# Layer 0 attention: the negative half of the ELU moves from the Vector engine to the Scalar engine, and the Vector step is reordered

A Trainium2 kernel in raw Bass, reviewed for correctness before it was run.

## The reference

~~~python
import numpy as np
import jax
import jax.numpy as jnp
def _softmax(x, axis=-1):
    return jax.nn.softmax(x, axis=axis)
def _gelu(x):
    return jax.nn.gelu(x, approximate=True)
def _silu(x):
    return jax.nn.silu(x)
def _sigmoid(x):
    return jax.nn.sigmoid(x)
def _layernorm(x, axis=-1, eps=1e-05):
    m = jnp.mean(x, axis=axis, keepdims=True)
    v = jnp.var(x, axis=axis, keepdims=True)
    return (x - m) / jnp.sqrt(v + eps)
def _scatter_add(tgt, idx, src, axis=0):
    return tgt.at[idx].add(src)
def _segment_sum(src, seg, n):
    return jax.ops.segment_sum(src, seg, n)
kernel_name = 'mk_adj_ffn_d2_adj_r2_2837a0'
def setup_inputs(seed: int=0):
    np.random.seed(seed)
    _w = jnp.asarray
    def _rec_inputs():
        import jax
        import jax.numpy as jnp
        _gk = jax.random.key(seed)
        x = -0.0002928 + 1 * jax.random.normal(jax.random.fold_in(_gk, 1), (128, 128, 128), jnp.float32)
        _a = jax.random.bernoulli(jax.random.fold_in(_gk, 2), 0.03125, (128, 128))
        _a = jnp.logical_or(_a, jnp.swapaxes(_a, -1, -2))
        _a = jnp.logical_or(_a, jnp.eye(128, dtype=bool))
        adj = _a.astype(jnp.int32)
        return (x, adj)
    x, adj = _rec_inputs()
    def _L0_gnn_setup():
        import jax, jax.numpy as jnp
        import numpy as np
        NEG_BIG = -9000000000000000.0
        key = jax.random.key(seed)
        k1, k2, k3, k4 = jax.random.split(key, 4)
        bs, N, Fin, Fout = (8, 1024, 128, 128)
        x = jax.random.normal(k1, (bs, N, Fin), dtype=jnp.float32)
        adj = jax.random.randint(k2, (N, N), 0, 2, dtype=jnp.int32)
        W = jax.random.normal(k3, (Fin, Fout), dtype=jnp.float32) * (1.414 / np.sqrt(Fin))
        a = jax.random.normal(k4, (2 * Fout, 1), dtype=jnp.float32) * 0.1
        return {'x': x, 'adj': adj, 'W': W, 'a': a}
    _L0_gnn_all = _L0_gnn_setup()
    _L0_gnn_in = {k: v for k, v in _L0_gnn_all.items() if k in ('W', 'a')}
    del _L0_gnn_all
    def _L0_ffn_setup():
        import jax, jax.numpy as jnp
        import numpy as np
        D_MODEL = 128
        EXPERT_DIM = 256
        NUM_EXPERTS = 8
        TOP_K = 2
        SEQ_LEN = 1024
        BATCH = 2
        key = jax.random.key(seed)
        ks = jax.random.split(key, 8)
        s = 0.02
        x = jax.random.normal(ks[0], (SEQ_LEN, BATCH, D_MODEL), dtype=jnp.float32)
        Wg = jax.random.normal(ks[1], (D_MODEL, NUM_EXPERTS), dtype=jnp.float32) * s
        bg = jax.random.normal(ks[2], (NUM_EXPERTS,), dtype=jnp.float32) * s
        bias = jnp.zeros((NUM_EXPERTS,), dtype=jnp.float32)
        W1 = jax.random.normal(ks[3], (NUM_EXPERTS, D_MODEL, EXPERT_DIM), dtype=jnp.float32) * s
        b1 = jax.random.normal(ks[4], (NUM_EXPERTS, EXPERT_DIM), dtype=jnp.float32) * s
        W2 = jax.random.normal(ks[5], (NUM_EXPERTS, EXPERT_DIM, D_MODEL), dtype=jnp.float32) * s
        b2 = jax.random.normal(ks[6], (NUM_EXPERTS, D_MODEL), dtype=jnp.float32) * s
        return {'x': x, 'Wg': Wg, 'bg': bg, 'bias': bias, 'W1': W1, 'b1': b1, 'W2': W2, 'b2': b2}
    _L0_ffn_all = _L0_ffn_setup()
    _L0_ffn_in = {k: v for k, v in _L0_ffn_all.items() if k in ('Wg', 'bg', 'bias', 'W1', 'b1', 'W2', 'b2')}
    del _L0_ffn_all
    def _L1_gnn_setup():
        import jax, jax.numpy as jnp
        import numpy as np
        ALPHA = 0.2
        MASK_VAL = -9000000000000000.0
        key = jax.random.key(seed)
        k1, k2, k3, k4 = jax.random.split(key, 4)
        B, N, F = (8, 512, 128)
        H, OUT = (4, 128)
        hs = OUT // H
        x = jax.random.normal(k1, (B, N, F), dtype=jnp.float32)
        adj = jax.random.randint(k2, (N, N), 0, 2, dtype=jnp.int32)
        wb = float(np.sqrt(6.0 / (F + hs)))
        ab = float(np.sqrt(6.0 / (H + 2 * hs)))
        W = jax.random.uniform(k3, (H, F, hs), dtype=jnp.float32, minval=-wb, maxval=wb)
        a = jax.random.uniform(k4, (H, 2 * hs), dtype=jnp.float32, minval=-ab, maxval=ab)
        return {'x': x, 'adj': adj, 'W': W, 'a': a}
    _L1_gnn_all = _L1_gnn_setup()
    _L1_gnn_in = {k: v for k, v in _L1_gnn_all.items() if k in ('W', 'a')}
    del _L1_gnn_all
    def _L1_ffn_setup():
        import jax, jax.numpy as jnp
        import numpy as np
        B, T, D, H, E = (16, 2048, 128, 256, 8)
        key = jax.random.key(seed)
        ks = jax.random.split(key, 5)
        x = jax.random.normal(ks[0], (B, T, D), dtype=jnp.float32)
        gate_w = jax.random.normal(ks[1], (D, E), dtype=jnp.float32) * 0.02
        gate_b = jnp.zeros((E,), dtype=jnp.float32)
        W1 = jax.random.normal(ks[2], (E, D, H), dtype=jnp.float32) * 0.02
        b1 = jnp.zeros((E, H), dtype=jnp.float32)
        W2 = jax.random.normal(ks[3], (E, H, D), dtype=jnp.float32) * 0.02
        b2 = jnp.zeros((E, D), dtype=jnp.float32)
        return {'x': x, 'gate_w': gate_w, 'gate_b': gate_b, 'W1': W1, 'b1': b1, 'W2': W2, 'b2': b2}
    _L1_ffn_all = _L1_ffn_setup()
    _L1_ffn_in = {k: v for k, v in _L1_ffn_all.items() if k in ('gate_w', 'gate_b', 'W1', 'b1', 'W2', 'b2')}
    del _L1_ffn_all
    return {'x': x, 'adj': adj, 'L0_gnn_W': _L0_gnn_in['W'], 'L0_gnn_a': _L0_gnn_in['a'], 'L0_ffn_Wg': _L0_ffn_in['Wg'], 'L0_ffn_bg': _L0_ffn_in['bg'], 'L0_ffn_bias': _L0_ffn_in['bias'], 'L0_ffn_W1': _L0_ffn_in['W1'], 'L0_ffn_b1': _L0_ffn_in['b1'], 'L0_ffn_W2': _L0_ffn_in['W2'], 'L0_ffn_b2': _L0_ffn_in['b2'], 'L1_gnn_W': _L1_gnn_in['W'], 'L1_gnn_a': _L1_gnn_in['a'], 'L1_ffn_gate_w': _L1_ffn_in['gate_w'], 'L1_ffn_gate_b': _L1_ffn_in['gate_b'], 'L1_ffn_W1': _L1_ffn_in['W1'], 'L1_ffn_b1': _L1_ffn_in['b1'], 'L1_ffn_W2': _L1_ffn_in['W2'], 'L1_ffn_b2': _L1_ffn_in['b2']}
def reference(x, adj, L0_gnn_W, L0_gnn_a, L0_ffn_Wg, L0_ffn_bg, L0_ffn_bias, L0_ffn_W1, L0_ffn_b1, L0_ffn_W2, L0_ffn_b2, L1_gnn_W, L1_gnn_a, L1_ffn_gate_w, L1_ffn_gate_b, L1_ffn_W1, L1_ffn_b1, L1_ffn_W2, L1_ffn_b2):
    import jax
    import jax.numpy as jnp
    def _L0_gnn_ref(x, adj, W, a):
        import jax, jax.numpy as jnp
        import numpy as np
        NEG_BIG = -9000000000000000.0
        alpha = 0.2
        h = jnp.matmul(x, W)
        Fout = h.shape[-1]
        a1, a2 = (a[:Fout, 0], a[Fout:, 0])
        s1 = jnp.einsum('bnf,f->bn', h, a1)
        s2 = jnp.einsum('bnf,f->bn', h, a2)
        e = jax.nn.leaky_relu(s1[:, :, None] + s2[:, None, :], negative_slope=alpha)
        attention = jnp.where(adj[None, :, :] > 0, e, NEG_BIG)
        attention = jax.nn.softmax(attention, axis=-1)
        h_prime = jnp.matmul(attention, h)
        return jax.nn.elu(h_prime)
    def _L0_ffn_ref(x, Wg, bg, bias, W1, b1, W2, b2):
        import jax, jax.numpy as jnp
        import numpy as np
        D_MODEL = 128
        EXPERT_DIM = 256
        NUM_EXPERTS = 8
        TOP_K = 2
        SEQ_LEN = 1024
        BATCH = 2
        x_flat = x.reshape(-1, D_MODEL)
        gate_logits = x_flat @ Wg + bg + bias
        topk_vals, topk_idx = jax.lax.top_k(gate_logits, TOP_K)
        topk_w = jax.nn.softmax(topk_vals, axis=-1)
        combine = (jax.nn.one_hot(topk_idx, NUM_EXPERTS, dtype=x.dtype) * topk_w[..., None]).sum(axis=1)
        h = jax.nn.relu(jnp.einsum('td,edh->teh', x_flat, W1) + b1)
        y = jnp.einsum('teh,ehd->ted', h, W2) + b2
        out = jnp.einsum('ted,te->td', y, combine)
        return out.reshape(x.shape)
    def _L1_gnn_ref(x, adj, W, a):
        import jax, jax.numpy as jnp
        import numpy as np
        ALPHA = 0.2
        MASK_VAL = -9000000000000000.0
        B, N, _ = x.shape
        H, _, hs = W.shape
        Wh = jnp.einsum('bnf,hfd->bhnd', x, W)
        a1, a2 = (a[:, :hs], a[:, hs:])
        ei = jnp.einsum('bhnd,hd->bhn', Wh, a1)
        ej = jnp.einsum('bhnd,hd->bhn', Wh, a2)
        e = ei[:, :, :, None] + ej[:, :, None, :]
        e = jnp.where(e > 0, e, ALPHA * e)
        e = jnp.where(adj[None, None] > 0, e, MASK_VAL)
        att = jax.nn.softmax(e, axis=-1)
        h = jnp.einsum('bhij,bhjd->bhid', att, Wh)
        h = h.transpose(0, 2, 1, 3).reshape(B, N, H * hs)
        return jax.nn.elu(h)
    def _L1_ffn_ref(x, gate_w, gate_b, W1, b1, W2, b2):
        import jax, jax.numpy as jnp
        import numpy as np
        B, T, D, H, E = (16, 2048, 128, 256, 8)
        Bb, Tt, Dd = x.shape
        Ee = gate_w.shape[1]
        xf = x.reshape(-1, Dd)
        N = xf.shape[0]
        logits = xf @ gate_w + gate_b
        probs = jax.nn.softmax(logits, axis=-1)
        top2_vals, top2_idx = jax.lax.top_k(probs, 2)
        cw = jnp.zeros((N, Ee), dtype=xf.dtype).at[jnp.arange(N)[:, None], top2_idx].add(top2_vals)
        def step(acc, params):
            w1, bb1, w2, bb2, we = params
            h = jax.nn.gelu(xf @ w1 + bb1, approximate=False)
            y = h @ w2 + bb2
            return (acc + we[:, None] * y, None)
        out, _ = jax.lax.scan(step, jnp.zeros_like(xf), (W1, b1, W2, b2, cw.T))
        return out.reshape(Bb, Tt, Dd)
    x = x + _L0_gnn_ref(_layernorm(x, axis=-1), adj, L0_gnn_W, L0_gnn_a)
    x = x + _L0_ffn_ref(_layernorm(x, axis=-1), L0_ffn_Wg, L0_ffn_bg, L0_ffn_bias, L0_ffn_W1, L0_ffn_b1, L0_ffn_W2, L0_ffn_b2)
    x = x + _L1_gnn_ref(_layernorm(x, axis=-1), adj, L1_gnn_W, L1_gnn_a)
    x = x + _L1_ffn_ref(_layernorm(x, axis=-1), L1_ffn_gate_w, L1_ffn_gate_b, L1_ffn_W1, L1_ffn_b1, L1_ffn_W2, L1_ffn_b2)
    return x
_drawn_inputs = setup_inputs
def setup_inputs(seed=0):
    import zlib
    import numpy as np
    out = dict(_drawn_inputs(seed))
    spreads = {'L0_ffn_bias': (0.0, 0.307),
     'L1_ffn_gate_b': (0.0, 0.782),
     'L1_ffn_b1': (0.0, 0.8),
     'L1_ffn_b2': (0.0, 0.433)}
    factors = {'L0_ffn_bg': 8.0,
     'L0_ffn_b1': 8.0,
     'L0_ffn_b2': 4.044,
     'L1_ffn_gate_w': 3.319,
     'L1_ffn_W1': 8.0,
     'L1_ffn_W2': 7.519}
    for name, (base, spread) in spreads.items():
        noise = np.random.default_rng([zlib.crc32(name.encode()), seed]).standard_normal(out[name].shape)
        drawn = base * np.exp(spread * noise) if base else spread * noise
        out[name] = jnp.asarray(drawn.astype(out[name].dtype))
    for name, factor in factors.items():
        out[name] = (out[name] * factor).astype(out[name].dtype)
    return out
~~~

## The kernel before

This version passed the check below.

Parts that the change does not touch are left out, as marked.

~~~python
from contextlib import ExitStack
import concourse.bass as bass
from concourse import mybir
F32 = mybir.dt.float32
BF16 = mybir.dt.bfloat16
I32 = mybir.dt.int32
U32 = mybir.dt.uint32
ALU = mybir.AluOpType
ACT = mybir.ActivationFunctionType
AX_X = mybir.AxisListType.X
P = 128
QG = 4
TQ = 8
RQ = 4
NE = 8
HID = 256
PAIRS = [(a, b) for a in range(NE) for b in range(a + 1, NE)]
NPAIR = len(PAIRS)
ROW = P + 5
SECOND = HID + 2
LAST = SECOND + HID
PACK = LAST + P // 2
EPS = 1e-5
ALPHA = 0.2
MASKED = -9.0e15
NEVER = -3.0e38
def build_program(nc, x, adj, gnn_w, gnn_a, gate_w, gate_b, w1, b1, w2, b2, consts, out):
    NG = x.shape[0]
    NQ = NG // QG
    NB = NQ // RQ
    RG = QG * RQ
    NT = NG + NPAIR - 1
    CAP = NG * P + P
    HEADS = (1, gnn_w[1].shape[0])
    MOMENTS = NQ + 5
    SPLIT_LINKS = 5
    N_CONSTS = 7 + len(gate_b) + 2 * HEADS[1]
    ROUTE_LINKS, PLACE_LINKS, PLAN_LINKS, PACK_LINKS = 24, 3, 21, 8
    TB = 2 * P
    assert NT <= TB and NB >= 4 and P % HEADS[1] == 0
    rows_dram = nc.dram_tensor("rows_by_pair", (NPAIR * CAP + P, ROW), F32).ap()
    between = nc.dram_tensor("between_blocks", (NG, P, P), F32).ap()
    with ExitStack() as ctx:
        def sb(name, shape, dt=F32):
            return ctx.enter_context(nc.sbuf_tensor(name, shape, dt))
        def sem(name):
            return ctx.enter_context(nc.semaphore(name))
        X = sb("X", [P, NG, ROW])
# ... lines 49 to 55 left out
        W = [sb(f"W{l}", [P, P]) for l in range(2)]
        WT = [sb(f"WT{l}", [P, P]) for l in range(2)]
        A = [sb(f"A{l}", [P, 2, HEADS[l]]) for l in range(2)]
# ... lines 59 to 86 left out
        rinv = sb("rinv", [P, QG * max(HEADS)])
        hp = two("hp", [P, QG * P])
        mn = two("mn", [P, QG * P])
        ex = two("ex", [P, QG * P])
        xn2 = two("xn2", [P, QG, P])
        xn2T = two("xn2T", [P, QG * P])
# ... lines 93 to 95 left out
        EX = sb("EX", [P, RG, NE])
# ... lines 97 to 142 left out
        bank = [ctx.enter_context(nc.psum_tensor(f"bank{k}", [P, 512], F32)) for k in range(8)]
        T_, H_, E_, PT_, O_, G_ = bank[0], bank[1], bank[2:4], bank[4], bank[5:7], bank[7]
        XT_, HH_, Y_ = bank[0:2], bank[2:6], bank[6:8]
# ... lines 146 to 154 left out
        pT_done, pT_copied, o_done = sem("pT_done"), sem("pT_copied"), sem("o_done")
        rinv_done, hp_done, mn_done, ex_done = sem("rinv_done"), sem("hp_done"), sem("mn_done"), sem("ex_done")
        pos_added, resid_done = sem("pos_added"), sem("resid_done")
        x2T_done, x2T_copied, logits_done, lg_done = sem("x2T_done"), sem("x2T_copied"), sem("logits_done"), sem("lg_done")
# ... lines 159 to 197 left out
        UNITS = (1, QG)
        BEHIND = (dict(scores=-1, leaky=0, exps=0, turn=1, mix=1), dict(scores=-1, leaky=1, exps=1, turn=2, mix=3))
# ... lines 200 to 280 left out
        def _(pool):
# ... lines 282 to 308 left out
            def deviations(l, t, lo, hi):
                n = l * MOMENTS + t + 1
                var = mv[t % RQ][:, lo:hi, :, 1].rearrange("p n g -> p (n g)")
                pool.wait_ge(moments, n)
                pool.tensor_scalar(var, var, EPS, None, ALU.add).then_inc(eps_added, 1)
                pool.wait_ge(eps_added, n)
                pool.tensor_tensor(var, var, neghalf[:, 0:(hi - lo) * QG], ALU.pow).then_inc(rstd, 1)
# ... lines 316 to 322 left out
            def row_moments(l, q, m):
# ... lines 324 to 329 left out
                pool.wait_ge(shifted, n)
                pool.tensor_scalar(shift2[q % 2][:, :], shift2[q % 2][:, :], -1.0, None,
                                   ALU.mult).then_inc(shift2_done, 1)
            def split_sums(q):
# ... lines 334 to 345 left out
            for l in range(2):
                for t in range(NQ + 15 + l):
# ... lines 348 to 358 left out
                    if 0 <= b < NB:
                        pool.wait_ge(slots_done, l * NB + b + 1)
                        for n in range(RG * b + QG * part, RG * b + QG * part + QG):
                            pool.indirect_dma_start(rows_dram,
                                                    bass.IndirectOffsetOnAxis(ap=idx_rows[l][:, n:n + 1], axis=0),
                                                    X[:, n, :], None).then_inc(scattered, 16)
                pool.wait_ge(table_done, l + 1)
                if l == 0:
# ... lines 367 to 375 left out
                def store_rows(t, j, b):
                    if there(t, 0, NT):
                        pool_held(yo_done, NT * l + t + 1)
                        pool.indirect_dma_start(result, bass.IndirectOffsetOnAxis(
                            ap=xs[j][:, ROW - 1:ROW].bitcast(U32), axis=0), yo[j % 4][:, :], None,
                            bounds_check=NG * P - 1, oob_is_err=False).then_inc(y_out[j % 4], 16)
                tile_steps(pool, store_rows, 0)
        @block.tensor
        def _(pe):
# ... lines 385 to 396 left out
            for l in range(2):
                H = HEADS[l]
# ... lines 399 to 410 left out
                def project(t, j):
                    if not there(t, 1, NQ):
                        return
                    G = l * NQ + t - 1
# ... lines 415 to 469 left out
                def mix(t, j, u0):
# ... lines 471 to 473 left out
                    G = l * NQ + q
                    k = ph % 2 if l == 0 else u % 2
                    if u == 0:
                        pe.wait_ge(h_copied, G + 1)
                        wait(pe, hp_done, G - 1)
                    pe.wait_ge(pT_copied, n + 1)
                    for i in range(4):
# ... lines 481 to 487 left out
                def transposes2(t, j):
                    if not there(t, 6, NQ):
                        return
                    if l:
                        pe.wait_ge(sums_copied, min(t, NQ) if isinstance(t, int) else t)
                    pe.wait_ge(xn2_ready, l * NQ + t - 5)
                    for g in range(QG):
                        mm = pe.transpose(T_[:, g * P:(g + 1) * P], xn2[j % 2][:, g, :], ident[:, :])
                    mm.then_inc(x2T_done, 1)
                def logits(t, j, B):
# ... lines 498 to 500 left out
                    G = l * NQ + t - lag
# ... lines 502 to 509 left out
                def ranks(t, j, B):
# ... lines 511 to 513 left out
                    pe.wait_ge(pc_done, l * NB + B - 2)
                    pe.wait_ge(lg_done, l * NQ + (min(t - 6, NQ) if isinstance(t, int) else t - 6))
                    pe.matmul(G_[:, 0:width], lower[:, :], pc[:, :], start=True, stop=False)
                    for s in range(1, RG + 1):
# ... lines 518 to 556 left out
                def tile(t, j, b):
                    T = NT * l + t
# ... lines 559 to 566 left out
                        for c in range(4):
                            mm = pe.matmul(HH_[k][:, c * P:(c + 1) * P],
                                           wst[k][:, c // 2, (c % 2) * P:(c % 2 + 1) * P], xsT[k % 2][:, :],
                                           start=True, stop=True)
                        mm.then_inc(hh_done, 1)
                    if there(t, 2, NT):
                        k = (j - 2) % 4
                        wait(pe, yo_done, T - 3)
                        pe.wait_ge(act_done, T - 1)
                        pe.matmul(Y_[k % 2][:, 0:2 * P], onesb[0:3, :], wst[k][0:3, :, LAST:PACK].bitcast(BF16),
                                  start=True, stop=False)
                        for e in range(2):
                            y = Y_[k % 2][:, e * P:(e + 1) * P]
                            for c in range(2):
                                mm = pe.matmul(y, hh[k % 2][:, 2 * e + c, :],
                                               wst[k][:, e, SECOND + c * P:SECOND + (c + 1) * P],
                                               start=False, stop=(e == c == 1))
                        mm.then_inc(y_done, 1)
                tile_steps(pe, tile, 2)
        @block.scalar
        def _(act):
            act.preload_act_table_set("exp_and_others")
            act.wait_ge(setup_pe, 1)
            for l in range(2):
                act.activation(WT[l][:, :], bank[l][:, 0:P], ACT.Copy).then_inc(setup_act, 1)
            act.wait_ge(setup_pe, 2)
            for c, repeated in enumerate((wa1, wa2)):
                act.activation(repeated[:, :], bank[2 + c][:, 0:P], ACT.Copy).then_inc(setup_act, 1)
            act.activation(wa[:, :], bank[4][:, 0:2 * HEADS[1]], ACT.Copy).then_inc(setup_act, 1)
            for l in range(2):
                H = HEADS[l]
                def copy_xT(t, j):
                    if there(t, 1, NQ):
                        act.wait_ge(xT_done, l * NQ + t)
                        act.activation(xnT[(j - 1) % 2][:, :], T_[:, :], ACT.Copy).then_inc(xT_copied, 1)
                def copy_sums(t, j):
                    if there(t, 1, NQ):
                        act.wait_ge(sums_done, t)
                        act.activation(sums[(j - 1) % 2][:, :, :].rearrange("p g c -> p (g c)"), T_[:, 0:QG * 2 * H],
                                       ACT.Copy).then_inc(sums_copied, 1)
                def copy_partsT(t, j):
                    if there(t, 2, NQ):
                        act.wait_ge(partsT_done, t - 1)
                        act.activation(partsT[j % 2][:, :], T_[:, 3 * P:4 * P].bitcast(BF16)[:, 0:P],
                                       ACT.Copy).then_inc(partsT_copied, 1)
                def copy_h(t, j):
                    if there(t, 1, NQ):
                        act.wait_ge(h_done, l * NQ + t)
                        act.activation(hsb[(j - 1) % 4][:, :], H_[:, :], ACT.Copy).then_inc(h_copied, 1)
                def rectify(t, j, u0):
                    q, ph, u, n, exists = unit(l, t, j, u0, None)
                    if exists:
                        k = ph % 2 if l == 0 else u % 2
                        act.wait_ge(max_done, n + 1)
                        act.activation(rel[k][:, :], E_[k][:, :], ACT.Relu, scale=1.0 - ALPHA).then_inc(rel_done, 1)
                def exps(t, j, u0):
                    q, ph, u, n, exists = unit(l, t, j, u0, "exps")
                    if exists:
                        k = ph % 2 if l == 0 else u % 2
                        act.wait_ge(e_done, n + 1)
                        for i in range(4):
                            ins = act.activation(ps[k][:, i * P:(i + 1) * P], es[k][:, i * P:(i + 1) * P], ACT.Exp,
                                                 bias=negm[ph if l == 0 else u][:, i:i + 1],
                                                 accum_out=rowsum[ph][:, 4 * u + i:4 * u + i + 1])
                        ins.then_inc(p_done, 1)
                def copy_pT(t, j, u0):
                    q, ph, u, n, exists = unit(l, t, j, u0, "turn")
                    if exists:
                        k = ph % 2 if l == 0 else u % 2
                        act.wait_ge(pT_done, n + 1)
                        act.activation(pT[k][:, :], PT_[:, :], ACT.Copy).then_inc(pT_copied, 1)
                def exp_neg(t, j):
                    if there(t, 4, NQ):
                        act.wait_ge(mn_done, l * NQ + t - 3)
                        act.activation(ex[j % 2][:, :], mn[j % 2][:, :], ACT.Exp).then_inc(ex_done, 1)
                def normalise2(t, j):
                    if there(t, 6, NQ):
                        k = j % 2
                        act.wait_ge(shift2_done, l * NQ + t - 5)
                        for g in range(QG):
                            ins = act.activation(xn2[k][:, g, :], graph(t - 6, g, 0, P), ACT.Identity,
                                                 bias=shift2[k][:, g:g + 1], scale=mv[(j - 1) % RQ][:, 1, g, 1:2])
                        ins.then_inc(xn2_ready, 1)
                def copy_x2T(t, j):
                    if there(t, 6, NQ):
                        act.wait_ge(x2T_done, l * NQ + t - 5)
                        act.activation(xn2T[j % 2][:, :], T_[:, :], ACT.Copy).then_inc(x2T_copied, 1)
                def exp_logits(t, j, B):
                    if j == 3 and there(t, 11, NQ):
                        act.wait_ge(lm_done, l * NB + B - 1)
                        act.activation(EX[:, :, :], lm[:, :, :], ACT.Exp).then_inc(EX_done, 1)
                def step(t, j, B):
                    if l == 0:
                        copy_pT(t, j, 0)
                        copy_xT(t, j)
                        rectify(t, j, 0)
                        normalise2(t, j)
                        exp_neg(t, j)
                        copy_h(t, j)
                        exps(t, j, 0)
                        copy_x2T(t, j)
                        exp_logits(t, j, B)
                    else:
                        late = later(l, t, j, B)
                        for u in range(4):
                            rectify(t, j, u)
                            exps(t, j, u)
                            copy_pT(t, j, u)
                            if u == 0:
                                copy_x2T(*late[0:2])
                            elif u == 1:
                                copy_xT(t, j)
                            elif u == 2:
                                exp_neg(*late[0:2])
                                copy_partsT(t, j)
                            else:
                                copy_sums(t, j)
                                copy_h(t, j)
                                exp_logits(*late)
                attention_steps(act, step, 8 + l)
                if l:
                    act.preload_act_table_set("gelu_and_others")
                act.wait_ge(plan, l * PLAN_LINKS + 1)
                zero_ends(act, range(1, NPAIR, 2))
                func = ACT.Gelu if l else ACT.Relu
                act.wait_ge(experts_in, 16 * 3 * NE * (l + 1))
                act.wait_ge(packed, (l + 1) * PACK_LINKS)
                act.wait_ge(table_done, l + 1)
                def tile(t, j, b):
                    T = NT * l + t
                    if there(t, 0, NT):
                        col = slice(t, t + 1) if isinstance(t, int) else bass.ds(t, 1)
                        expert = act.value_load(table[2:3, col], min_val=0, max_val=NE - 1)
                        act.activation(wst[j % 4][:, 1, :], experts[:, bass.ds(expert, 1), :].rearrange(
                            "p a c -> p (a c)"), ACT.Copy).then_inc(staged_upper, 1)
                        act.wait_ge(xsT_done, T + 1)
                        act.activation(xsT[j % 2][:, :], XT_[j % 2][:, 0:P], ACT.Copy).then_inc(xsT_copied, 1)
                    if there(t, 1, NT):
                        k = (j - 1) % 4
                        act.wait_ge(hh_done, T)
                        for c in range(4):
                            ins = act.activation(hh[k % 2][:, c, :], HH_[k][:, c * P:(c + 1) * P], func,
                                                 bias=wst[k][:, c // 2, HID + c % 2:HID + c % 2 + 1])
                        ins.then_inc(act_done, 1)
                tile_steps(act, tile, 1)
                if l == 0:
                    act.preload_act_table_set("exp_and_others")
        @block.vector
        def _(dve):
            def linker(s, before, links):
                done = [0]
                def run(ins):
                    done[0] += 1
                    assert done[0] <= links
                    ins.then_inc(s, 1)
                    dve.wait_ge(s, before + done[0])
                return run
            def held(s, value):
                dve.wait_ge(s, value)
                dve.sem_inc(absorbed, 1)
            dve.wait_ge(consts_in, 16 * N_CONSTS)
            dve.tensor_scalar(maskneg[:, :], adj_i[:, :], 0, MASKED, ALU.is_le, ALU.mult).then_inc(consts_dve, 1)
            dve.tensor_tensor(gbias[0][:, :], gb_in[:, 0, :], gb_in[:, 1, :], ALU.add).then_inc(consts_dve, 1)
            dve.tensor_copy(gbias[1][:, :], gb_in[:, 2, :]).then_inc(consts_dve, 1)
            dve.wait_ge(consts_pool, 4)
            for l in range(2):
                H = HEADS[l]
                def norm_moments(t, j, B):
                    back = 5 + l
                    norms = [(0, t)] * there(t, 0, NQ) + [(1, t - back)] * there(t, back, NQ)
                    if not norms:
                        return
                    if there(t, 0, NQ):
                        held(x_in[j], (B + (l * NB + 1)) * 16)
                    if there(t, back, NQ):
                        held(resid_done, l * NQ + t - back + 1)
                    for i, q in norms:
                        for g in range(QG):
                            ins = dve.bn_stats(st[j][:, i, g, :], graph(q, g, 0, P))
                    ins.then_inc(stats_done, 1)
                    held(stats_done, l * MOMENTS + t + 1)
                    for i, q in norms:
                        for g in range(QG):
                            ins = dve.bn_aggr(mv[j][:, i, g, :], st[j][:, i, g, :])
                    ins.then_inc(moments, 1)
                def maxima(t, j, u0):
                    q, ph, u, n, exists = unit(l, t, j, u0, None)
                    if not exists:
                        return
                    k = ph % 2 if l == 0 else u % 2
                    dve.wait_ge(s_done, n + 1)
                    dve.tensor_reduce(nmx[k][:, :], E_[k][:, :].rearrange("p (b c) -> p b c", b=4), AX_X, ALU.max,
                                      negate=True).then_inc(max_done, 1)
                def negated_leaky_max(t, j, u0):
                    q, ph, u, n, exists = unit(l, t, j, u0, None)
                    if not exists:
                        return
                    k = ph % 2 if l == 0 else u % 2
                    dve.wait_ge(max_done, n + 1)
                    dve.scalar_tensor_tensor(negm[ph if l == 0 else u][:, :], nmx[k][:, :], ALPHA, nmx[k][:, :],
                                             ALU.mult, ALU.min)
                def leaky(t, j, u0):
                    q, ph, u, n, exists = unit(l, t, j, u0, "leaky")
                    if not exists:
                        return
                    k = ph % 2 if l == 0 else u % 2
                    dve.wait_ge(rel_done, n + 1)
                    dve.scalar_tensor_tensor(es[k][:, :], E_[k][:, :], ALPHA, rel[k][:, :], ALU.mult,
                                             ALU.add).then_inc(e_done, 1)
                def invert_sums(t, j):
                    if not there(t, 4, NQ):
                        return
                    dve.wait_ge(o_done, t - 3 if l == 0 else NQ + (t - 3) * QG)
                    dve.reciprocal(rinv[:, 0:QG * H], rowsum[j][:, 0:QG * H]).then_inc(rinv_done, 1)
                def weigh(t, j):
                    if not there(t, 4, NQ):
                        return
                    G = l * NQ + t - 4
                    k = j % 2
                    dve.wait_ge(rinv_done, G + 1)
                    dve.tensor_tensor(hp[k][:, :].rearrange("p (b c) -> p b c", b=QG * H),
                                      O_[j % 2][:, :].rearrange("p (b c) -> p b c", b=QG * H),
                                      each(rinv[:, 0:QG * H], P // H), ALU.mult).then_inc(hp_done, 1)
                    dve.wait_ge(hp_done, G + 1)
                    dve.tensor_scalar(mn[k][:, :], hp[k][:, :], 0.0, None, ALU.min).then_inc(mn_done, 1)
                def add_positive(t, j):
                    if not there(t, 4, NQ):
                        return
                    k = j % 2
                    dve.wait_ge(mn_done, l * NQ + t - 3)
                    h3 = hp[k][:, :].rearrange("p (g d) -> p g d", g=QG)
                    dve.scalar_tensor_tensor(h3, h3, 0.0, xcols(t - 4, 0, P), ALU.max, ALU.add).then_inc(pos_added, 1)
                def residual(t, j):
                    if not there(t, 4, NQ):
                        return
                    G = l * NQ + t - 4
                    k = j % 2
                    h3 = hp[k][:, :].rearrange("p (g d) -> p g d", g=QG)
                    dve.wait_ge(pos_added, G + 1)
                    dve.wait_ge(ex_done, G + 1)
                    dve.scalar_tensor_tensor(xcols(t - 4, 0, P), ex[k][:, :].rearrange("p (g d) -> p g d", g=QG), -1.0,
                                             h3, ALU.add, ALU.add).then_inc(resid_done, 1)
                def take_logits(t, j):
                    if not there(t, 7, NQ):
                        return
                    ph = (j - 7) % 4
                    dve.wait_ge(logits_done, l * NQ + t - 6)
                    dve.tensor_tensor(lg[:, QG * ph:QG * ph + QG, :],
                                      G_[:, 480:480 + QG * NE].rearrange("p (g e) -> p g e", g=QG),
                                      along(gbias[l][:, :], QG), ALU.add).then_inc(lg_done, 1)
                def first_of(link, values, peak, onehot):
                    link(dve.tensor_tensor(eq[:, :, :], values, each(peak, NE), ALU.is_equal))
                    link(dve.tensor_tensor(eq[:, :, :], eq[:, :, :], along(revidx, RG), ALU.mult))
                    link(dve.tensor_reduce(c1[:, :], eq[:, :, :], AX_X, ALU.max))
                    link(dve.tensor_tensor(onehot, eq[:, :, :], each(c1[:, :], NE), ALU.is_equal))
                def choose(t, j, B):
                    V = dve
                    back = 2 if j >= 2 else 3
                    if not there(t, {2: 10, 3: 11, 0: 12, 1: 13}[j], NQ):
                        return
                    b = B - back
                    N = l * NB + b
                    done = {2: 0, 3: 6, 0: 12, 1: 17}[j]
                    link = linker(route, N * ROUTE_LINKS + done, ROUTE_LINKS - done)
                    if j == 2:
                        V.wait_ge(lg_done, (N + 1) * RQ)
                        link(V.tensor_scalar(lgb[:, :, :], lg[:, :, :], 1.0, None, ALU.mult))
                        link(V.tensor_reduce(m1[:, :], lgb[:, :, :], AX_X, ALU.max))
                        V.tensor_tensor(lm[:, :, :], lgb[:, :, :], each(m1[:, :], NE), ALU.subtract).then_inc(lm_done, 1)
                        first_of(link, lgb[:, :, :], m1[:, :], oh[:, :, :])
                    elif j == 3:
                        link(V.scalar_tensor_tensor(l2[:, :, :], oh[:, :, :], NEVER, lgb[:, :, :], ALU.mult, ALU.add))
                        link(V.tensor_reduce(m1[:, :], l2[:, :, :], AX_X, ALU.max))
                        first_of(link, l2[:, :, :], m1[:, :], sel[:, :, :])
                    elif j == 0:
                        link(V.tensor_tensor(sel[:, :, :], sel[:, :, :], oh[:, :, :], ALU.add))
                        link(V.tensor_tensor(tmp8[:, :, :], sel[:, :, :], along(pow2, RG), ALU.mult))
                        link(V.tensor_reduce(code[:, :], tmp8[:, :, :], AX_X, ALU.add))
                        V.tensor_tensor(pc[:, 0:RG * NPAIR].rearrange("p (g c) -> p g c", g=RG), along(pairconst, RG),
                                        each(code[:, :], NPAIR), ALU.is_equal).then_inc(pc_done, 1)
                        V.wait_ge(EX_done, N + 1)
                        link(V.tensor_tensor(tmp8[:, :, :], sel[:, :, :], EX[:, :, :], ALU.mult))
                        link(V.tensor_reduce(den[:, :], (EX if l else tmp8)[:, :, :], AX_X, ALU.add))
                    else:
                        link(V.reciprocal(den[:, :], den[:, :]))
                        link(V.tensor_tensor(cw[:, :, :], tmp8[:, :, :], each(den[:, :], NE), ALU.mult))
                        link(V.tensor_tensor(cwh[:, :, :], along(pow2x2, RG), each(code[:, :], NE), ALU.is_gt))
                        link(V.tensor_tensor(cwh[:, :, :], cwh[:, :, :], cw[:, :, :], ALU.mult))
                        link(V.tensor_reduce(wpair[:, :, 1], cwh[:, :, :], AX_X, ALU.add))
                        link(V.tensor_tensor(cw[:, :, :], cw[:, :, :], cwh[:, :, :], ALU.subtract))
                        link(V.tensor_reduce(wpair[:, :, 0], cw[:, :, :], AX_X, ALU.add))
                        V.tensor_scalar(xcols_of_batch(b, P + 2, P + 4), wpair[:, :, :], 1.0, None, ALU.mult)
                def xcols_of_batch(b, lo, hi):
                    if isinstance(b, int):
                        return X[:, RG * b:RG * b + RG, lo:hi]
                    return X[:, bass.ds(b * RG, RG), lo:hi]
                def place(t, j, B):
                    if j != 2 or not there(t, 14, NQ):
                        return
                    b = B - 3
                    N = l * NB + b
                    link = linker(placing, N * PLACE_LINKS, PLACE_LINKS)
                    dve.wait_ge(ranks_done, N + 1)
                    ranks = G_[:, 0:RG * NPAIR].rearrange("p (g c) -> p g c", g=RG)
                    link(dve.tensor_tensor(slm[:, :, :], ranks, along(base[:, :], RG), ALU.add))
                    link(dve.tensor_tensor(slm[:, :, :], slm[:, :, :],
                                           pc[:, 0:RG * NPAIR].rearrange("p (g c) -> p g c", g=RG), ALU.mult))
                    link(dve.tensor_reduce(slotf[:, :], slm[:, :, :], AX_X, ALU.add))
                    dve.tensor_scalar(of_batch(idx_rows[l], b), slotf[:, :], 1.0, None, ALU.mult)
                    dve.tensor_tensor(base[:, :], base[:, :], G_[:, RG * NPAIR:(RG + 1) * NPAIR],
                                      ALU.add).then_inc(slots_done, 1)
                def step(t, j, B):
                    if l == 0:
                        invert_sums(t, j)
                        maxima(t, j, 0)
                        weigh(t, j)
                        negated_leaky_max(t, j, 0)
                        norm_moments(t, j, B)
                        add_positive(t, j)
                        leaky(t, j, 0)
                        take_logits(t, j)
                        residual(t, j)
                        place(t, j, B)
                        choose(t, j, B)
                    else:
                        late = later(l, t, j, B)
                        for u in range(4):
                            if u == 1:
                                invert_sums(*late[0:2])
                            leaky(t, j, u)
                            maxima(t, j, u)
                            if u == 0:
                                take_logits(*late[0:2])
                            elif u == 1:
                                weigh(*late[0:2])
                            elif u == 2:
                                add_positive(*late[0:2])
                            else:
                                residual(*late[0:2])
                            negated_leaky_max(t, j, u)
                            if u == 0:
                                norm_moments(t, j, B)
                            elif u == 1:
                                place(*late)
                            elif u == 2:
                                choose(*late)
                def pack_b2():
                    link = linker(packed, l * PACK_LINKS, PACK_LINKS)
                    dve.wait_ge(b2_in, 16 * (l + 1))
                    for k in range(3):
                        link(dve.tensor_copy(b2_part[:, k, :], b2_rows[:, :]))
                        if k < 2:
                            link(dve.tensor_tensor(b2_rows[:, :], b2_rows[:, :], b2_part[:, k, :], ALU.subtract))
                    link(dve.tensor_scalar(b2_rows[:, :], b2_part[:, 0, :], ident[0:3, 0:1], None, ALU.mult))
                    link(dve.scalar_tensor_tensor(b2_rows[:, :], b2_part[:, 1, :], ident[0:3, 1:2], b2_rows[:, :],
                                                ALU.mult, ALU.add))
                    link(dve.scalar_tensor_tensor(experts[0:3, :, LAST:PACK].bitcast(BF16),
                                                b2_part[:, 2, :].rearrange("p (e d) -> p e d", e=NE), ident[0:3, 2:3],
                                                b2_rows[:, :].rearrange("p (e d) -> p e d", e=NE), ALU.mult, ALU.add))
                if l:
                    dve.wait_ge(padded, 16 * (NPAIR + 1))
                dve.tensor_copy(base[:, :], region).then_inc(base_reset, 1)
                dve.wait_ge(base_reset, l + 1)
                attention_steps(dve, step, 11 + l)
                link = linker(plan, l * PLAN_LINKS, PLAN_LINKS)
                V = dve
                V.wait_ge(slots_done, (l + 1) * NB)
                link(V.tensor_copy(base_i[:, :], base[:, :]))
                link(V.tensor_tensor(cnt[:, :], base[:, :], region, ALU.subtract))
                link(V.tensor_scalar(cnt_i[:, :], cnt[:, :], float(P - 1), None, ALU.add))
                link(V.tensor_scalar(cnt_j[:, :], cnt_i[:, :], P.bit_length() - 1, None, ALU.arith_shift_right))
                link(V.tensor_copy(ntile[:, :], cnt_j[:, :]))
                link(V.tensor_tensor_scan(cum[:, :], ones_pair[:, :], ntile[:, :], 0.0, ALU.mult, ALU.add))
                link(V.tensor_tensor(shift[:, :], cum[:, :], ntile[:, :], ALU.subtract))
                link(V.scalar_tensor_tensor(shift[:, :], shift[:, :], float(P), region, ALU.mult, ALU.subtract))
                link(V.tensor_tensor(le[:, :, :], along(cum[:, :], 2), each(tile_no[:, :], NPAIR), ALU.is_le))
                for k, grow in enumerate((grow_region, grow_lower, grow_upper, ntile[:, :])):
                    link(V.tensor_tensor(lx[:, :, :], le[:, :, :], along(grow, 2), ALU.mult))
                    link(V.tensor_reduce(tvals[:, :, k] if k < 3 else tstart[:, :], lx[:, :, :], AX_X, ALU.add))
                link(V.tensor_scalar(tvals[:, :, 2], tvals[:, :, 2], 1.0, None, ALU.add))
                link(V.tensor_tensor(tvalid[:, :], cum[:, NPAIR - 1:NPAIR].to_broadcast([P, 2]), tile_no[:, :],
                                     ALU.is_gt))
                link(V.tensor_tensor(tstart[:, :], tile_no[:, :], tstart[:, :], ALU.subtract))
                link(V.tensor_tensor(tstart[:, :], tstart[:, :], tvalid[:, :], ALU.mult))
                V.scalar_tensor_tensor(tvals[:, :, 0], tstart[:, :], float(P), tvals[:, :, 0], ALU.mult,
                                       ALU.add).then_inc(tvals_done, 1)
                V.wait_ge(tableT_done, l + 1)
                V.tensor_copy(table[:, :], T_[0:3, 0:TB]).then_inc(table_done, 1)
                pack_b2()
                V.wait_ge(experts_in, 16 * 3 * NE * (l + 1))
                V.wait_ge(table_done, l + 1)
                def tile(t, j, b):
                    T = NT * l + t
# ... lines 960 to 985 left out
_INS = ['x', 'adj', 'L0_gnn_W', 'L0_gnn_a', 'L0_ffn_Wg', 'L0_ffn_bg', 'L0_ffn_bias', 'L0_ffn_W1', 'L0_ffn_b1',
# ... lines 987 to 993 left out
def kernel(**inputs):
# ... lines 995 to 1002 left out
    for name, a in given.items():
        arrays[f"in_{name}_dram"] = a
        aps[name] = nc.dram_tensor(f"in_{name}_dram", a.shape, _mybir.dt.from_np(a.dtype), kind="ExternalInput").ap()
    out = nc.dram_tensor("out_dram", given['x'].shape, F32, kind="ExternalOutput").ap()
# ... lines 1007 to 1010 left out
~~~

## The change

The change takes one full-width pass per step off the Vector engine in the first attention layer. The Scalar engine now forms `Relu(-hp)`, which is minus `min(hp, 0)`, and the exponential that follows restores the sign with `scale=-1.0`. `leaky` moves ahead of `add_positive` in the Vector step, so the softmax path is served while the Scalar engine produces `mn`. Layer 1 keeps its Vector-engine minimum and a scale of 1.0.

~~~diff
--- before.py
+++ after.py
@@ -634,12 +634,17 @@
                     if exists:
                         k = ph % 2 if l == 0 else u % 2
                         act.wait_ge(pT_done, n + 1)
                         act.activation(pT[k][:, :], PT_[:, :], ACT.Copy).then_inc(pT_copied, 1)
+                def negated_min(t, j):
+                    if there(t, 4, NQ):
+                        act.wait_ge(hp_done, l * NQ + t - 3)
+                        act.activation(mn[j % 2][:, :], hp[j % 2][:, :], ACT.Relu, scale=-1.0).then_inc(mn_done, 1)
                 def exp_neg(t, j):
                     if there(t, 4, NQ):
                         act.wait_ge(mn_done, l * NQ + t - 3)
-                        act.activation(ex[j % 2][:, :], mn[j % 2][:, :], ACT.Exp).then_inc(ex_done, 1)
+                        act.activation(ex[j % 2][:, :], mn[j % 2][:, :], ACT.Exp,
+                                       scale=1.0 if l else -1.0).then_inc(ex_done, 1)
                 def normalise2(t, j):
                     if there(t, 6, NQ):
                         k = j % 2
                         act.wait_ge(shift2_done, l * NQ + t - 5)
@@ -659,8 +664,9 @@
                     if l == 0:
                         copy_pT(t, j, 0)
                         copy_xT(t, j)
                         rectify(t, j, 0)
+                        negated_min(t, j)
                         normalise2(t, j)
                         exp_neg(t, j)
                         copy_h(t, j)
                         exps(t, j, 0)
@@ -786,10 +792,11 @@
                     dve.wait_ge(rinv_done, G + 1)
                     dve.tensor_tensor(hp[k][:, :].rearrange("p (b c) -> p b c", b=QG * H),
                                       O_[j % 2][:, :].rearrange("p (b c) -> p b c", b=QG * H),
                                       each(rinv[:, 0:QG * H], P // H), ALU.mult).then_inc(hp_done, 1)
-                    dve.wait_ge(hp_done, G + 1)
-                    dve.tensor_scalar(mn[k][:, :], hp[k][:, :], 0.0, None, ALU.min).then_inc(mn_done, 1)
+                    if l:
+                        dve.wait_ge(hp_done, G + 1)
+                        dve.tensor_scalar(mn[k][:, :], hp[k][:, :], 0.0, None, ALU.min).then_inc(mn_done, 1)
                 def add_positive(t, j):
                     if not there(t, 4, NQ):
                         return
                     k = j % 2
@@ -881,10 +888,10 @@
                         maxima(t, j, 0)
                         weigh(t, j)
                         negated_leaky_max(t, j, 0)
                         norm_moments(t, j, B)
+                        leaky(t, j, 0)
                         add_positive(t, j)
-                        leaky(t, j, 0)
                         take_logits(t, j)
                         residual(t, j)
                         place(t, j, B)
                         choose(t, j, B)
~~~

## The check

The check is the build for the chip, then a run in the instruction-level simulator with its race detector on. The run must end, and the outputs must be finite and agree with the reference within bounds. The ways it can end:

A. it passes
B. a data race: two accesses to the same memory (SBUF, PSUM or DRAM) that nothing orders, a PSUM bank conflict among them
C. a semaphore race: a wait that different increments can meet, or an increment or clear that is not ordered with a wait and can change what the wait sees
D. deadlock or hang: instructions wait on each other for ever, whether the build finds the cycle, the simulator stops, or the run times out
E. NaN or inf turns up in an output or on the way
F. wrong values: finite, but they differ from the reference by more than the check allows
G. a read of memory that was never written or still holds another tile's data, or an access out of bounds
H. the build refuses the kernel: no space, an operand or instruction that the hardware rules do not allow, or a check of the builder such as low-precision accumulation
I. the chip stops the program with an error

## The review, before the run

Setup: `NG` is 128 and `QG` is 4, so `NQ` is 32. In layer 0, `weigh`, `negated_min`, `exp_neg`, `add_positive` and `residual` all exist for t = 4..35 and work on group t-4.

**`hp[k]`, the riskiest buffer.** `add_positive` overwrites `hp` in place, and the Scalar engine now reads it.
- Write to read: `negated_min` waits `hp_done >= t-3`, which is the increment `weigh(t)` makes (G+1 = t-3).
- Read to overwrite: `add_positive` waits `mn_done >= t-3`, which `negated_min(t)` raises on completion.
- The removed `dve.wait_ge(hp_done, G + 1)` also covered the Vector engine's own read after write. That order now runs `weigh` → `hp_done` → Scalar → `mn_done` → `add_positive`. The same chain protects the single `rinv` buffer before `invert_sums(t+1)` rewrites it.

**`mn[k]`, two buffers.** `negated_min(t)` rewrites what `exp_neg(t-2)` read. `residual(t-2)` waited for that read through `ex_done`, it precedes `weigh(t)` on the Vector engine, and `hp_done` carries the order back. `exp_neg(t)` waits on `mn_done` although the producer is now its own engine, so the read after write is explicit.

**`ex[k]`.** `exp_neg(t)` must not overwrite what `residual(t-2)` reads. Formerly a Vector-engine `mn_done` gave this order. Now `exp_neg(t)` follows `negated_min(t)`, which waited for `weigh(t)`, which follows `residual(t-2)`. The order survives.

**`mn_done`, now raised by two engines.** The Scalar engine raises it 32 times in layer 0 and the Vector engine 32 times in layer 1. The last layer-0 `add_positive` (t = 35) waits for 32, so the first Vector increment to 33 follows every Scalar increment. The Scalar engine's wait for 32 is past too, because `residual(35)` waited for `ex_done` 32. Layer 1 waits are `NQ + t - 3`, starting at 33. No wait can be met by the wrong increment.

**Deadlock, the place that deserves the least trust.** `add_positive(t)` now depends on Scalar work ahead of `negated_min(t)`: `copy_pT(t)`, `copy_xT(t)`, `rectify(t)` and step t-1.
- While `leaky(t)` exists it already waits for `rectify(t)`, so the Vector engine already depended on all of that before `take_logits` and `choose`.
- `negated_min(t)` adds only a wait for `weigh(t)`, which is earlier in the Vector step than either moved call.
- `normalise2(t)` now sits behind `hp_done(t)`. While `rectify(t)` exists, its `max_done` wait already put `invert_sums(t)` and `maxima(t)` ahead of `normalise2(t)`. `weigh` adds only `rinv_done`, from the same engine.
- In the drain steps without `leaky`, `residual(t)` already required `exp_neg(t)`, which lies later in the Scalar step. The only work newly placed after the wait is `take_logits(t)`. `ranks` does wait on `lg_done`, but a TensorE order that blocked `copy_pT` on it would have hung in steady state through `leaky`. The TensorE step order is not shown, so this rests on the earlier pass.
- `exp_logits` at j = 3 waits for `choose` at the previous Vector step, which needs only an earlier `negated_min`. There is no cycle.

**Swap of `leaky` and `add_positive`.** They share no buffer. `leaky` uses `E_`, `rel` and `es`; `add_positive` uses `hp` and `X`. `e_done` comes earlier, and `exps` still finds `negm` written because `negated_leaky_max` precedes `leaky`.

**PSUM.** The new instruction touches only SBUF. The readers of `O_`, `E_` and `G_` keep their waits.

**Numerics.** `Relu(-1.0*hp)` is exactly `-min(hp, 0)`, and `exp(-1.0*mn)` receives the old argument, at most 0. Layer 1 uses scale 1.0 and its own minimum, so the signs agree in both layers. `negated_min` is called only in the `l == 0` branch.

**Build.** `Relu` with an immediate scale is already used by `rectify`, and the Trainium skill's "ScalarE: Activation LUTs" lists relu with exp in `exp_and_others`. Shapes are [128, 512] F32 on both sides, and no new allocation or semaphore appears.

Chances: A 0.92, B 0.025, C 0.015, D 0.02, E 0.002, F 0.008, G 0.003, H 0.005, I 0.002.

Forecast: A

## The result

The version passed the check.

## Which parts matter

Each of these was run through the same check:

- the change without its part at lines 641 to 641 (from `act.activation(ex[j % 2][:, :], mn[j % 2][:, :], ACT.Exp).then_inc(ex_`) of the kernel before: gave wrong values ("output 0 (128, 128, 128): relative error 1.179e+00 (under 2e-2 is asked for); farthest at (62, 100, 114): 201.92088317871094 for 2.601125478744507")
- the change without its part at lines 790 to 791 (from `dve.wait_ge(hp_done, G + 1)`) of the kernel before: failed with a data race ("RaceCondition: Single-core race (core 0) / WRITE(mn0) without proper synchronization with prior op WRITE(mn0) which is DVE instruction #46, but this WRITE is only synchronized with DVE instructions through #45. / Prior Instruction I-10094 : DVE TensorScalarPtr wait:S[hp_done]>=1 out=[dt.float32@mn0_set:[[512, 128], [1, 512]]] in=[dt.float32@hp0_set:[[512, 128], [1, 512]], 0] op0=AluOpType.min reverse0=False op1=AluOpType.bypass reverse1=False apply_transpose=False is_tensor_scalar_addr=False is_scalar_tensor_tensor=False is_tensor_tensor_scan=False negat")

## Why

The change gives `mn` a new producer in layer 0. The two runs with a part left out show that its halves need each other.

**Sign.** The old Vector pass wrote `min(hp, 0)`. The new `negated_min` writes `Relu(-hp)`, which is the negative of that. `scale=1.0 if l else -1.0` restores the argument, so `exp` again receives a value of at most 0.
- Without that part, layer 0 takes `exp` of a value of at least 0. That run gave wrong values, with a relative error of 1.179 against 2e-2.
- Layer 1 still writes the plain minimum, so it needs 1.0. A fixed -1.0 would turn the sign there (not run).

**One writer of `mn` per layer.** The Vector minimum is now under `if l:`, and `negated_min` is called only in the `l == 0` branch.
- With the Vector minimum kept in both layers, the check reported a race on WRITE(mn0). The earlier write is a `TensorScalarPtr` with `op0=AluOpType.min` and `wait:S[hp_done]>=1`.
- That wait is `G + 1` with G = 0, so it is layer 0, t = 4.
- The later write is synchronised "only … through #45" while the minimum is #46. This fits `act.wait_ge(hp_done, l * NQ + t - 3)`, which waits for `weigh` but not for the pass after it.
- `mn_done` would also have risen twice per group there. The race came first, so the counts were not tested.

**`hp` overwritten in place.** `add_positive` writes `hp` over itself while the Scalar engine now reads it. `negated_min` raises `mn_done` when it completes, and the kept line `dve.wait_ge(mn_done, l * NQ + t - 3)` in `add_positive` waits for that. Dropping this wait as a leftover of the old producer would let the overwrite meet the read (not run).

**The removed Vector wait.** `dve.wait_ge(hp_done, G + 1)` told the Vector engine that its own `weigh` had finished. In layer 0 the fact now returns by way of the Scalar engine: `weigh`, `hp_done`, `negated_min`, `mn_done`, `add_positive`. It covers the write of `hp` and the read of the single buffer `rinv`, which `invert_sums` rewrites in the next step.

**Reuse of `mn` and `ex`.** Both have two buffers. `residual(t-2)` waits for `ex_done` and precedes `weigh(t)` in Vector order, and `negated_min(t)` waits for `weigh(t)`. So the earlier read of `mn` and the earlier read of `ex` have both ended before the Scalar engine rewrites them.

**Two engines on one semaphore.** With `NQ` = 32, the Scalar engine raises `mn_done` 32 times in layer 0 and the Vector engine 32 times in layer 1. The Vector engine passes its wait for 32 in `add_positive` at t = 35 before it can raise 33, and the Scalar engine's own wait for 32 is past by then because `residual` at t = 35 waits for `ex_done`, so no increment meets a wait meant for another.

**Order inside the Scalar step.** `negated_min` stands before `exp_neg`, which waits for the value it raises. In the opposite order, `exp_neg` would stand first as the waiter and the increment would lie behind it in the same program, so the engine would stop (not run).

**Not settled.** The swap of `leaky` and `add_positive` was not run alone. By the printed code they share no buffer. The TensorE step order is largely not printed, so freedom from deadlock rests on the passing run as much as on reading. Nothing shows whether the change saves time.

## On a chip

The pass says nothing about speed: the Trainium skill's "ScalarE: Activation LUTs" advises Vector rather than Scalar for `relu`, so whether moving this pass pays on a chip is open. That the semaphore chain orders the accesses on silicon as it does in the simulator rests on the code alone.

## The review in hindsight

The forecast was right. What decided it was following the removed wait to what it had protected: "That order now runs `weigh` → `hp_done` → Scalar → `mn_done` → `add_positive`", extended to `rinv`. The sign check ("`exp(-1.0*mn)` receives the old argument") and the split of `mn_done` by layer also hold. The run without the new scale confirms that the sign matters.

The review treated the Vector minimum under `if l:` mainly as a count of increments and did not name the write-after-write on `mn` that it prevents. The run with that part left out failed exactly there. The review called deadlock the least trusted place and admitted that this leaned on the earlier pass. No run with a part left out tests it.

## What to carry to other kernels

When a pass moves to another engine, check that the old engine no longer writes the buffer in the steps that moved. A run here that kept both writers raced, because the new writer waited only for the instruction before the old one. If the moved pass stores a negated value, the consumer must carry the sign in the same layers; the run without that gave wrong values. For every wait that is deleted, list all the accesses it covered and name the chain that now covers each one.
